# A change to a kernel

A Trainium2 kernel in raw Bass. Each change is traced through the code before it is run; then its result is given, and at the end why.

## The inputs

From the reference program:

~~~python
kernel_name = 'mk_gnn_preln_d2_gnn_r8_95fdd9'
~~~

The reference program's inputs, by name, type and shape:

~~~text
x: float32 [6250, 128]
src: int32 [106250]
dst: int32 [106250]
edge_attr_128: float32 [106250, 128]
L0_gnn_W1: float32 [128, 128]
L0_gnn_b1: float32 [128]
L0_gnn_W2: float32 [128, 128]
L0_gnn_b2: float32 [128]
L1_gnn_W_msg: float32 [256, 128]
L1_gnn_b_msg: float32 [128]
L1_gnn_W_upd: float32 [256, 128]
L1_gnn_b_upd: float32 [128]
L1_gnn_gamma: float32 [128]
L1_gnn_beta: float32 [128]
~~~

## The kernel

This version passes the check below. Parts that the changes do not touch are left out, as marked.

~~~python
import concourse.bass as bass
from concourse import mybir
from contextlib import ExitStack
P = 128
TILES = 8
W = 96
RING = 4
CB = 4
CH = CB * P
HT = 16
PAD_DST = 16384
PAD_LIMIT = 8192
EPS = 1e-5
def gnn_program(nc, x, src, dst, edge, W1, b1, W2, b2, W_msg, b_msg, W_upd, b_upd, gamma, beta, out):
    f32, i32, bf16 = mybir.dt.float32, mybir.dt.int32, mybir.dt.bfloat16
    ALU, ACT, AX = mybir.AluOpType, mybir.ActivationFunctionType, mybir.AxisListType
    N = x.shape[0]
    E = src.shape[0]
    SE = P * TILES
    NS = -(-E // (SE * RING)) * RING
    FULL = E // SE
    LAST = E - FULL * SE
    assert NS == FULL + 1 and LAST > 0 and NS <= P
    BODIES = NS // RING
    NCH = -(-N // CH)
    NB = NCH * CB
    NP = NB * P
    assert NCH % 2 == 1 and NCH >= 5
    XB = N // P
    XR = N - XB * P
    HI = -(-N // P)
    NW = -(-N // W)
    assert NW * W <= NP and N - 1 + W <= NP and N < PAD_LIMIT
    GROUPS = NS * TILES // HT
    assert GROUPS % 2 == 0 and GROUPS >= 6
    table = nc.dram_tensor("table", (NP, P), f32, kind="Internal").ap()
    ctx = ExitStack()
    with ctx:
        def sb(name, shape, dt=f32):
            return ctx.enter_context(nc.sbuf_tensor(name, shape, dt))
        def sem(name):
            return ctx.enter_context(nc.semaphore(name))
# ... lines 43 to 73 left out
        acc = sb("acc", [P, NP])
        dinv_bc = sb("dinv_bc", [P, NP])
        rc_bc = sb("rc_bc", [P, NP])
        node_u = sb("node_u", [P, NB, P])
        hT_all = node_u[:, :, :].rearrange("p b f -> p (b f)")
        hb_all = dinv_bc[:, :].rearrange("p (b f) -> p b f", f=P)
        count = sb("count", [P, NB])
        dinv = sb("dinv", [P, NB])
        rcount = sb("rcount", [P, NB])
        neg_mean = sb("neg_mean", [P, NB])
        sq_sum = sb("sq_sum", [P, NB])
# ... lines 85 to 90 left out
        C = NS * TILES
        assert 4 * C <= NP
        dst_col, hi_i, lo_i = [dinv_bc[:, n * C:(n + 1) * C].bitcast(i32) for n in range(3)]
        hilo = dinv_bc[:, 3 * C:4 * C].bitcast(bf16)
        hi_col, lo_col = hilo[:, 0:C], hilo[:, C:2 * C]
        G = sb("G", [P, RING, TILES, P])
# ... lines 97 to 111 left out
        banks = [ctx.enter_context(nc.psum_tensor(f"bank{i}", [P, 512], f32)) for i in range(8)]
# ... lines 113 to 134 left out
        s_selfT = sem("s_selfT")
        s_acc0 = sem("s_acc0")
        s_diag = sem("s_diag")
        s_dbc = sem("s_dbc")
        s_dbcc = sem("s_dbcc")
# ... lines 140 to 150 left out
        s_c = {n: sem("s_c_" + n) for n in
               ("z", "tr", "zero", "x2", "bn", "std", "rstd", "h", "hT", "hTc", "hTa", "hw", "t3", "hb")}
        s_started_pool = sem("s_started_pool")
        s_started_pe = sem("s_started_pe")
# ... lines 155 to 177 left out
        s_msg = sem("s_msg")
        s_d = {n: sem("s_d_" + n) for n in
               ("z", "mm", "u", "tr", "bn", "std", "rstd", "n", "g", "b", "fin")}
        s_out = [sem(f"s_out{h}") for h in range(2)]
        block = ctx.enter_context(nc.Block())
        def bc_free(ap, n):
            return ap.rearrange("p (k o) -> p k o", o=1).to_broadcast([ap.shape[0], ap.shape[1], n])
        def bc_mid(ap, k):
            return ap.rearrange("p (o n) -> p o n", o=1).to_broadcast([ap.shape[0], k, ap.shape[1]])
        def cols(ap, c):
            return ap[:, bass.ds(c * CH, CH)]
        def blk(ap, c):
            return ap[:, bass.ds(c * CB, CB)]
        def q3(ap):
            return ap.rearrange("p (k f) -> p k f", f=P)
        def pipeline(eng, *steps):
            lags = [lag for lag, _ in steps]
            def turn(t):
                for lag, step in steps:
                    c = t - lag
                    if 0 <= c < NCH:
                        step(c, c, c % 2, c // 2)
            first = max(lags) + 2
            pairs = max(0, (NCH - first) // 2)
            if pairs < 2:
                pairs = 0
            for t in range(first if pairs else NCH + max(lags)):
                turn(t)
            if pairs:
                with eng.Fori(1, pairs + 1) as i:
                    for b in range(2):
                        for lag, step in steps:
                            at = first - 2 + b - lag
                            step(2 * i + at, 2, at % 2, i + at // 2)
                for t in range(first + 2 * pairs, NCH + max(lags)):
                    turn(t)
        def chunks(eng, step):
            pipeline(eng, (0, step))
        def bodies(eng, step):
            step(0, True, False)
            with eng.Fori(1, BODIES - 1) as i:
                step(i, False, False)
            step(BODIES - 1, False, True)
        def counter(eng, started):
            return lambda: eng.sem_inc(started, 1)
        def table_chunk(c):
            return table[bass.ds(c * CH, CH), :].rearrange("(k p) f -> p k f", p=P)
        STORES = [16 * (NCH - NCH // 2), 16 * (NCH // 2)]
        LEAD = GROUPS // 2 - 1 - NCH
        assert LEAD >= 2
        N_WEIGHTS = 6
        N_BIASES = 6
        def from_psum(b):
            return [banks[b + h][:, :].rearrange("p (j s) -> p s j", s=P)[:, 0:NS, :] for h in range(2)]
        @block.sync
        def _(sp):
            sp.wait_ge(s_pad, 1)
            rows = FULL * SE
            sp.dma_start(dst_rows[0:FULL, :], dst[0:rows].rearrange("(s e) -> s e", e=SE)).then_inc(s_idx[0], 16)
            sp.dma_start(dst_rows[FULL:NS, SE - LAST:SE], dst[rows:E].rearrange("(s e) -> s e", s=1)).then_inc(s_idx[0], 16)
            sp.dma_start(src_rows[0:FULL, :], src[0:rows].rearrange("(s e) -> s e", e=SE)).then_inc(s_idx[1], 16)
            sp.dma_start(src_rows[FULL:NS, :], src[E - SE:E].rearrange("(s e) -> s e", s=1)).then_inc(s_idx[1], 16)
            sp.wait_ge(s_pad, 2)
            sp.dma_start(x_sb[:, 0:XB, :], x[0:XB * P, :].rearrange("(b p) f -> p b f", p=P)).then_inc(s_x, 16)
            sp.dma_start(x_sb[0:XR, XB, :], x[XB * P:N, :]).then_inc(s_x, 16)
            def load_edges(i, u, row, wait):
                if wait:
                    sp.wait_ge(s_eT, 2 * RING * i - 2 * RING + 2 * u + 2)
                sp.dma_start(edges[:, u, :, :].rearrange("p j f -> p (j f)"),
                             edge[row, :].rearrange("(p j) f -> p (j f)", p=P)).then_inc(s_e[u], 16)
            def store_scaled(c, n, h, m):
                sp.wait_ge(s_t1, c + 1)
                sp.dma_start(table_chunk(c), blk(node_u, c)).then_inc(s_tab[h], 16)
            chunks(sp, store_scaled)
            sp.wait_ge(s_relT, 1)
            sp.wait_ge(s_red, 4)
            for u in range(RING):
                load_edges(0, u, slice(u * SE, (u + 1) * SE), False)
            def store_second(c, n, h, m):
                sp.wait_ge(s_t, c + 1)
                sp.dma_start(table_chunk(c), q3(st[:, h])).then_inc(s_tab[h], 16)
            chunks(sp, store_second)
            def store_third(c, n, h, m):
                sp.wait_ge(s_c["t3"], c + 1)
                sp.dma_start(table_chunk(c), q3(st[:, h])).then_inc(s_tab[h], 16)
            chunks(sp, store_third)
            with sp.Fori(1, BODIES - 1) as i:
                for u in range(RING):
# ... lines 266 to 271 left out
            def store_out(c, n, h, m):
                sp.wait_ge(s_d["fin"], c + 1)
                sp.dma_start(out[bass.ds(c * CH, CH), :].rearrange("(k p) f -> p k f", p=P),
                             q3(y[:, h])).then_inc(s_out[h], 16)
# ... lines 276 to 285 left out
            if N > whole * CH:
                sp.wait_ge(s_d["fin"], whole + 1)
                tail = q3(y[:, whole % 2])
                for b in range(whole * CB, HI):
# ... lines 290 to 295 left out
        def _(pool):
            pool.memset(dst_rows[:, :], PAD_DST).then_inc(s_pad, 1)
            pool.memset(x_sb[:, XB:NB, :], 0.0).then_inc(s_pad, 1)
            pool.memset(ident[:, :], 0.0).then_inc(s_pool0, 1)
            pool.wait_ge(s_pool0, 1)
            pool.affine_select(out=ident[:, :], in_=ident[:, :], compare_op=ALU.not_equal, fill=1.0,
                               base=0, pattern=[[-1, P]], channel_multiplier=1).then_inc(s_pool0, 1)
            pool.iota(iota_i[:, :], pattern=[[1, P]], base=0, channel_multiplier=0).then_inc(s_pool0, 1)
            pool.iota(window_i[:, :], pattern=[[W, NW]], base=0, channel_multiplier=0).then_inc(s_pool0, 1)
            pool.memset(ones[:, :], 1.0).then_inc(s_pool0, 1)
            pool.memset(zeros[:, :], 0.0).then_inc(s_pool0, 1)
            pool.memset(eps_col[:, :], EPS).then_inc(s_pool0, 1)
            next_supertile = counter(pool, s_started_pool)
            def gather_phase(ph):
                def body(i, first, last):
                    for u in range(RING):
                        if not (ph == 0 and first):
                            pool.wait_ge(s_free, RING * i + (ph * NS + u - RING + 1))
                        pool.wait_ge(s_idxr, RING * i + (ph * NS + u + 1))
                        for h in range(2):
                            pool.wait_ge(s_tab[h], STORES[h] * (ph + 1))
                        next_supertile()
                        for j in range(TILES):
                            pool.indirect_dma_start(
                                out=G[:, u, j, :], out_offset=None, in_=table,
                                in_offset=bass.IndirectOffsetOnAxis(ap=idx_ring[:, u, j:j + 1], axis=0),
                            ).then_inc(s_g[u], 16)
                bodies(pool, body)
            gather_phase(0)
            gather_phase(1)
            def third_z(c, n, h, m):
                if n >= 2:
                    pool.wait_ge(s_c["tr"], c - 1)
                pool.tensor_tensor(z[:, h], cols(acc, c), cols(dinv_bc, c), ALU.mult).then_inc(s_c["z"], 1)
            def keep_h(c, n, h, m):
                pool.wait_ge(s_c["h"], c + 1)
                pool.wait_ge(s_c["z"], c + 1)
                pool.tensor_tensor(blk(hb_all, c), q3(y[:, h]), bc_mid(beta_bc[:, :], CB),
                                   ALU.add).then_inc(s_c["hb"], 1)
            pool.wait_ge(s_free, 2 * NS)
            pool.wait_ge(s_loads, 16 * (N_WEIGHTS + N_BIASES))
            pipeline(pool, (0, third_z), (3, keep_h))
            gather_phase(2)
            def end_z(c, n, h, m):
                if n >= 2:
                    pool.wait_ge(s_d["mm"], c - 1)
                pool.tensor_tensor(z[:, h], cols(acc, c), cols(rc_bc, c), ALU.mult).then_inc(s_d["z"], 1)
            def times_gamma(c, n, h, m):
                pool.wait_ge(s_d["n"], c + 1)
                pool.tensor_tensor(q3(st[:, h]), q3(st[:, h]), bc_mid(gamma_bc[:, :], CB),
                                   ALU.mult).then_inc(s_d["g"], 1)
            pool.wait_ge(s_free, 3 * NS)
            pool.wait_ge(s_dbcc, 2 * NCH)
            pipeline(pool, (0, end_z), (4, times_gamma))
        @block.scalar
        def _(act):
            for dram, tile in ((W1, w1[:, :]), (W2, w2[:, :]),
                               (W_msg[0:P, :], w_node[:, 0:P]), (W_upd[0:P, :], w_node[:, P:2 * P]),
                               (W_msg[P:2 * P, :], w_edge[:, :]), (W_upd[P:2 * P, :], w_mean[:, :])):
                act.dma_start(tile, dram).then_inc(s_loads, 16)
            for dram, tile in ((b1, b1_col), (b_upd, bupd_col)):
                act.dma_start(tile[:, :], dram.rearrange("(p o) -> p o", o=1)).then_inc(s_loads, 16)
            for dram, tile in ((b2, b2_bc), (b_msg, bmsg_bc), (gamma, gamma_bc), (beta, beta_bc)):
                act.dma_start(tile[:, :], dram.rearrange("(o f) -> o f", o=1).to_broadcast([P, P])).then_inc(s_loads, 16)
            act.wait_ge(s_idx[1], 32)
            act.activation(src_f, src_rows, ACT.Copy).then_inc(s_srcf, 1)
            act.wait_ge(s_split, 1)
            act.activation(hi_col, hi_i, ACT.Copy).then_inc(s_hilo, 1)
            act.wait_ge(s_split, 2)
            act.activation(lo_col, lo_i, ACT.Copy).then_inc(s_hilo, 1)
            act.wait_ge(s_idxT, 2)
            for b, ps in enumerate(from_psum(2)):
                last = act.activation(src_col[:, :, 4 * b:4 * b + 4], ps, ACT.Copy)
            last.then_inc(s_srccol, 1)
            act.wait_ge(s_pool0, 7)
            act.wait_ge(s_x, 32)
            def first_mean(c, n, h, m):
                for k in range(CB):
                    last = act.activation(node_u[:, bass.ds(c * CB + k, 1), :], x_sb[:, bass.ds(c * CB + k, 1), :],
                                          ACT.Copy, scale=-1.0 / P,
                                          accum_out=neg_mean[:, bass.ds(c * CB + k, 1)])
                last.then_inc(s_mean, 1)
            def first_squares(c, n, h, m):
                act.wait_ge(s_mean, c + 1)
                for k in range(CB):
                    last = act.activation(rc_bc[:, bass.ds((c * CB + k) * P, P)], x_sb[:, c * CB + k, :], ACT.Square,
                                          bias=neg_mean[:, bass.ds(c * CB + k, 1)],
                                          accum_out=sq_sum[:, bass.ds(c * CB + k, 1)])
                last.then_inc(s_sq, 1)
            pipeline(act, (0, first_mean), (1, first_squares))
            act.wait_ge(s_sq, NCH)
            act.activation(rstd[:, :], sq_sum[:, :], ACT.Sqrt, scale=1.0 / P, bias=eps_col[:, 0:1]).then_inc(s_std, 1)
            act.wait_ge(s_rstd, 2)
            def first_h(c, n, h, m):
                if n >= 2:
                    act.wait_ge(s_hTp, c - 1)
                for k in range(CB):
                    last = act.activation(z[:, h, k * P:(k + 1) * P], x_sb[:, c * CB + k, :], ACT.Relu,
                                          scale=rstd[:, bass.ds(c * CB + k, 1)], bias=nmr[:, bass.ds(c * CB + k, 1)])
                last.then_inc(s_h, 1)
            def first_hT(c, n, h, m):
                act.wait_ge(s_hTp, c + 1)
                if n >= 2:
                    act.wait_ge(s_hw, c - 1)
                act.activation(hT[:, h], banks[h][:, :], ACT.Copy).then_inc(s_hTc, 1)
            def first_hw(c, n, h, m):
                act.wait_ge(s_hw, c + 1)
                act.activation(blk(node_u, c), q3(banks[2 + h][:, :]), ACT.Copy).then_inc(s_u, 1)
            pipeline(act, (0, first_h), (1, first_hT), (2, first_hw))
            act.wait_ge(s_degree, 1)
            act.activation(dinv[:, :], count[:, :], ACT.Sqrt, bias=ones[:, 0:1]).then_inc(s_sdeg, 1)
            def fill_indices(ph, i, u, first):
                if not (ph == 0 and first):
                    act.wait_ge(s_g[u], 16 * TILES * i + 16 * TILES * BODIES * ph)
                act.activation(idx_ring[:, u, :], src_col[:, RING * i + u, :], ACT.Copy).then_inc(s_idxr, 1)
            act.wait_ge(s_srccol, 1)
            fill_indices(0, 0, 0, True)
            fill_indices(0, 0, 1, True)
            def copy_own(c, n, h, m):
                act.wait_ge(s_t1, c + 1)
                if n >= 2:
                    act.wait_ge(s_selfT, c - 1)
                act.activation(q3(st[:, h]), blk(node_u, c), ACT.Copy).then_inc(s_own, 1)
            def own_rows(c, n, h, m):
                act.wait_ge(s_selfT, c + 1)
                act.activation(cols(acc, c), banks[h][:, :], ACT.Copy).then_inc(s_acc0, 1)
            pipeline(act, (0, copy_own), (2, own_rows))
            for ph, rows in enumerate((dinv_bc, rc_bc)):
                def broadcast_rows(c, n, h, m):
                    act.wait_ge(s_dbc, ph * NCH + c + 1)
                    act.activation(cols(rows, c), banks[2 + h][:, :], ACT.Copy).then_inc(s_dbcc, 1)
                chunks(act, broadcast_rows)
            def gcn_phase(ph):
                if ph:
                    fill_indices(ph, 0, 0, True)
                    fill_indices(ph, 0, 1, True)
                def body(i, first, last):
                    for u in range(RING):
                        if not (last and u >= RING - 2):
                            fill_indices(ph, i if u < 2 else i + 1, (u + 2) % RING, first and u < 2)
                bodies(act, body)
            gcn_phase(0)
            def second_z(c, n, h, m):
                act.wait_ge(s_z, c + 1)
                act.activation(z[:, h], z[:, h], ACT.Relu, bias=b1_col[:, 0:1]).then_inc(s_zr, 1)
            def second_own(c, n, h, m):
                act.wait_ge(s_selfT, NCH + c + 1)
                act.activation(cols(acc, c), banks[2 + h][:, :], ACT.Copy).then_inc(s_acc0, 1)
            pipeline(act, (0, second_z), (2, second_own))
            gcn_phase(1)
            def third_std(c, n, h, m):
                act.wait_ge(s_c["bn"], 2 * CB * c + 2 * CB)
                act.activation(cstd[:, h], cmv[:, h, :, 1], ACT.Sqrt, bias=eps_col[:, 0:1]).then_inc(s_c["std"], 1)
            def third_h(c, n, h, m):
                act.wait_ge(s_c["rstd"], 2 * c + 2)
                if n >= 2:
                    act.wait_ge(s_c["hT"], c - 1)
                    act.wait_ge(s_c["hb"], c - 1)
                for k in range(CB):
                    last = act.activation(y[:, h, k * P:(k + 1) * P], x_sb[:, c * CB + k, :], ACT.Relu,
                                          scale=crstd[:, h, k:k + 1], bias=cnmr[:, h, k:k + 1])
                last.then_inc(s_c["h"], 1)
            def third_hT(c, n, h, m):
                act.wait_ge(s_c["hT"], c + 1)
                if n >= 2:
                    act.wait_ge(s_c["hw"], c - 1)
                act.activation(hT[:, h], banks[2 + h][:, :], ACT.Copy).then_inc(s_c["hTc"], 1)
                act.activation(cols(hT_all, c), banks[2 + h][:, :], ACT.Copy).then_inc(s_c["hTa"], 1)
            pipeline(act, (2, third_h), (3, third_hT), (0, third_std))
            def copy_edges(i, u, first):
                for half in range(2):
                    n = 2 * RING * i + 2 * u + half
                    act.wait_ge(s_eT, n + 1)
                    if not first:
                        act.wait_ge(s_m, n - 1)
                    act.activation(edgeT[:, half], banks[half][:, :], ACT.Copy).then_inc(s_eTc, 1)
# ... lines 472 to 474 left out
            def message_body(i, first, last):
                for u in range(RING):
                    if not (last and u == RING - 1):
                        copy_edges(i if u < RING - 1 else i + 1, (u + 1) % RING, False)
                    if not (last and u >= RING - 2):
                        fill_indices(2, i if u < 2 else i + 1, (u + 2) % RING, False)
                    for half in range(2):
                        act.wait_ge(s_msum, 2 * RING * i + 2 * u + half + 1)
                        act.activation(G[:, u, 4 * half:4 * half + 4, :], G[:, u, 4 * half:4 * half + 4, :],
                                       ACT.Relu).then_inc(s_msg, 1)
            bodies(act, message_body)
            def end_update(c, n, h, m):
                act.wait_ge(s_d["mm"], c + 1)
                if n >= 2:
                    act.wait_ge(s_d["tr"], c - 1)
                act.activation(hT[:, h], banks[h][:, :], ACT.Identity, bias=bupd_col[:, 0:1]).then_inc(s_d["u"], 1)
            def end_std(c, n, h, m):
                act.wait_ge(s_d["bn"], 2 * CB * c + 2 * CB)
                act.activation(cstd[:, h], cmv[:, h, :, 1], ACT.Sqrt, bias=eps_col[:, 0:1]).then_inc(s_d["std"], 1)
            def end_norm(c, n, h, m):
                act.wait_ge(s_d["rstd"], 2 * c + 2)
                if n >= 2:
                    act.wait_ge(s_d["b"], c - 1)
                for k in range(CB):
                    last = act.activation(st[:, h, k * P:(k + 1) * P], banks[2 + h][:, k * P:(k + 1) * P], ACT.Identity,
                                          scale=crstd[:, h, k:k + 1], bias=cnmr[:, h, k:k + 1])
                last.then_inc(s_d["n"], 1)
            pipeline(act, (0, end_update), (3, end_norm), (2, end_std))
        @block.tensor
        def _(pe):
            pe.wait_ge(s_pool0, 7)
            pe.wait_ge(s_dve0, 1)
            for j in range(TILES):
                last = pe.transpose(banks[j // 4][:, (j % 4) * P:(j % 4) * P + NS],
                                    dst_f[:, :].rearrange("s (p j) -> s p j", j=TILES)[:, :, j],
                                    ident[0:NS, 0:NS])
            last.then_inc(s_idxT, 1)
            pe.wait_ge(s_srcf, 1)
            for j in range(TILES):
                last = pe.transpose(banks[2 + j // 4][:, (j % 4) * P:(j % 4) * P + NS],
                                    src_f[:, :].rearrange("s (p j) -> s p j", j=TILES)[:, :, j],
                                    ident[0:NS, 0:NS])
            last.then_inc(s_idxT, 1)
            def hist(g, h, start, stop):
                pe.wait_ge(s_hist, g + 1)
                for t in range(HT):
                    last = pe.matmul(banks[7][:, 0:HI], oh_lo[:, h, :, t], oh_hi[:, h, :, t],
                                     start=start and t == 0, stop=stop and t == HT - 1)
                last.then_inc(s_histmm, 1)
            def first_tr(c, n, h, m):
                pe.wait_ge(s_h, c + 1)
                if n >= 2:
                    pe.wait_ge(s_hTc, c - 1)
                for k in range(CB):
                    last = pe.transpose(banks[h][:, k * P:(k + 1) * P], z[:, h, k * P:(k + 1) * P], ident[:, :])
                last.then_inc(s_hTp, 1)
            def first_mm(c, n, h, m):
                pe.wait_ge(s_hTc, c + 1)
                if n >= 2:
                    pe.wait_ge(s_u, c - 1)
                for k in range(CB):
                    last = pe.matmul(banks[2 + h][:, k * P:(k + 1) * P], hT[:, h, k * P:(k + 1) * P], w1[:, :],
                                     start=True, stop=True)
                last.then_inc(s_hw, 1)
# ... lines 539 to 546 left out
            def beside(c, n, h, m):
                hist(2 * c + 2 * LEAD, 0, False, False)
                hist(2 * c + 2 * LEAD + 1, 1, False, False)
                first_tr(c, n, h, m)
            pipeline(pe, (0, beside), (1, first_mm))
            hist(GROUPS - 2, 0, False, False)
            hist(GROUPS - 1, 1, False, True)
            def own_rows(c, n, h, m):
                pe.wait_ge(s_own, c + 1)
                if n == 0:
                    pe.wait_ge(s_u, NCH)
                if n >= 2:
                    pe.wait_ge(s_acc0, c - 1)
                for k in range(CB):
                    last = pe.transpose(banks[h][:, k * P:(k + 1) * P], st[:, h, k * P:(k + 1) * P], ident[:, :])
                last.then_inc(s_selfT, 1)
            chunks(pe, own_rows)
            pe.wait_ge(s_span, 1)
            pe.transpose(banks[4][0:1, 0:NS], base_span[:, 0:1], ident[0:NS, 0:NS])
            pe.transpose(banks[4][0:1, P:P + NS], base_span[:, 1:2], ident[0:NS, 0:NS]).then_inc(s_base, 1)
            pe.wait_ge(s_flag, 1)
            pe.matmul(banks[5][0:NS, 0:1], ones[0:1, 0:NS], is_banded[0:1, 0:1], start=True, stop=True).then_inc(s_band, 1)
            pe.wait_ge(s_rel, 1)
            for j in range(TILES):
                last = pe.transpose(banks[4 + j // 4][:, (j % 4) * P:(j % 4) * P + NS],
                                    dst_f[:, :].rearrange("s (p j) -> s p j", j=TILES)[:, :, j],
                                    ident[0:NS, 0:NS])
            last.then_inc(s_relT, 1)
            for ph in range(2):
                def broadcast_rows(c, n, h, m):
                    pe.wait_ge(s_diag, ph * NCH + c + 1)
                    if ph or n >= 2:
                        pe.wait_ge(s_dbcc, ph * NCH + (c - 1 if n >= 2 else 0))
                    pe.matmul(banks[2 + h][:, :], ones[:, :], z[:, h], start=True, stop=True).then_inc(s_dbc, 1)
                chunks(pe, broadcast_rows)
            nwin = pe.value_load(nwin_i[0:1, 0:1], min_val=1, max_val=NW)
            next_supertile = counter(pe, s_started_pe)
            done = pe.alloc_register("windows_pe")
            pe.reg_mov(done, 0)
            def sum_supertile(u):
                next_supertile()
                with pe.Fori(0, nwin):
                    pe.reg_add(done, done, 1)
                    d = pe.snap(done)
                    pe.wait_ge(s_oh, d)
                    for j in range(TILES):
                        last = pe.matmul(banks[6][:, 0:W], G[:, u, j, :], oh[:, j, :], start=j == 0, stop=j == TILES - 1)
                    last.then_inc(s_agg, 1)
            def gcn_phase(ph):
                with pe.Fori(0, BODIES) as i:
                    for u in range(RING):
                        pe.wait_ge(s_g[u], 16 * TILES * i + 16 * TILES * (BODIES * ph + 1))
                        sum_supertile(u)
            gcn_phase(0)
            def second_mm(c, n, h, m):
                pe.wait_ge(s_zr, c + 1)
                if n >= 2:
                    pe.wait_ge(s_t, c - 1)
                for k in range(CB):
                    last = pe.matmul(banks[h][:, k * P:(k + 1) * P], z[:, h, k * P:(k + 1) * P], w2[:, :],
                                     start=True, stop=True)
                last.then_inc(s_zw, 1)
            def second_own(c, n, h, m):
                pe.wait_ge(s_t, c + 1)
                if n >= 2:
                    pe.wait_ge(s_acc0, NCH + c - 1)
                for k in range(CB):
                    last = pe.transpose(banks[2 + h][:, k * P:(k + 1) * P], st[:, h, k * P:(k + 1) * P], ident[:, :])
                last.then_inc(s_selfT, 1)
            pipeline(pe, (0, second_mm), (2, second_own))
            gcn_phase(1)
            def third_tr(c, n, h, m):
                pe.wait_ge(s_c["z"], c + 1)
                if n >= 2:
                    pe.wait_ge(s_c["x2"], c - 1)
                for k in range(CB):
                    last = pe.transpose(banks[h][:, k * P:(k + 1) * P], z[:, h, k * P:(k + 1) * P], ident[:, :])
                last.then_inc(s_c["tr"], 1)
            def third_hT(c, n, h, m):
                pe.wait_ge(s_c["h"], c + 1)
                if n >= 2:
                    pe.wait_ge(s_c["hTa"], c - 1)
                for k in range(CB):
                    last = pe.transpose(banks[2 + h][:, k * P:(k + 1) * P], y[:, h, k * P:(k + 1) * P], ident[:, :])
                last.then_inc(s_c["hT"], 1)
            def third_mm(c, n, h, m):
                pe.wait_ge(s_c["hTc"], c + 1)
                if n >= 2:
                    pe.wait_ge(s_c["t3"], c - 1)
                for k in range(CB):
                    last = pe.matmul(banks[4 + h][:, k * P:(k + 1) * P], hT[:, h, k * P:(k + 1) * P],
                                     w_node[:, 0:P], start=True, stop=True)
                last.then_inc(s_c["hw"], 1)
            pipeline(pe, (0, third_tr), (3, third_hT), (4, third_mm))
            def transpose_edges(i, u, n):
                pe.wait_ge(s_e[u], 16 * i + 16)
                for half in range(2):
                    if n >= 1:
                        pe.wait_ge(s_eTc, 2 * RING * i + 2 * u + half - 1)
                    for k in range(4):
                        last = pe.transpose(banks[half][:, k * P:(k + 1) * P], edges[:, u, 4 * half + k, :], ident[:, :])
                    last.then_inc(s_eT, 1)
            def edge_products(i, u, n):
                for half in range(2):
                    m = 2 * RING * i + 2 * u + half
                    pe.wait_ge(s_eTc, m + 1)
                    if n >= 2:
                        pe.wait_ge(s_msum, m - 3)
                    for k in range(4):
                        last = pe.matmul(banks[2 + 2 * (u % 2) + half][:, k * P:(k + 1) * P],
                                         edgeT[:, half, k * P:(k + 1) * P], w_edge[:, :], start=True, stop=True)
                    last.then_inc(s_m, 1)
            pe.wait_ge(s_c["t3"], NCH)
            pe.wait_ge(s_c["hTa"], NCH)
            transpose_edges(0, 0, 0)
            edge_products(0, 0, 0)
            def message_body(i, first, last):
                for u in range(RING):
                    if not (last and u == RING - 1):
                        nxt = (i if u < RING - 1 else i + 1, (u + 1) % RING)
                        n = u + 1 if first else 9
                        transpose_edges(*nxt, n)
                        edge_products(*nxt, n)
                    pe.wait_ge(s_msg, 2 * RING * i + 2 * u + 2)
                    sum_supertile(u)
            bodies(pe, message_body)
            def end_update(c, n, h, m):
                pe.wait_ge(s_d["z"], c + 1)
                if n >= 2:
                    pe.wait_ge(s_d["u"], c - 1)
                pe.matmul(banks[h][:, :], w_node[:, P:2 * P], cols(hT_all, c), start=True, stop=False)
                pe.matmul(banks[h][:, :], w_mean[:, :], z[:, h], start=False, stop=True).then_inc(s_d["mm"], 1)
            def end_tr(c, n, h, m):
                pe.wait_ge(s_d["u"], c + 1)
                if n >= 2:
                    pe.wait_ge(s_d["n"], c - 1)
                for k in range(CB):
                    last = pe.transpose(banks[2 + h][:, k * P:(k + 1) * P], hT[:, h, k * P:(k + 1) * P], ident[:, :])
                last.then_inc(s_d["tr"], 1)
            pe.wait_ge(s_msum, 2 * NS)
            pipeline(pe, (0, end_update), (1, end_tr))
        @block.vector
        def _(dve):
            next_norm = counter(dve, s_started_dve)
            dve.wait_ge(s_idx[0], 32)
            dve.tensor_copy(dst_f, dst_rows).then_inc(s_dve0, 1)
            dve.wait_ge(s_pool0, 7)
            dve.tensor_copy(iota_hist, bc_free(iota_i[:, :], HT))
            dve.tensor_copy(iota_w[:, :], iota_i[:, 0:W])
            dve.tensor_copy(window_off[:, :], window_i[:, :])
            dve.memset(count[:, :], 0.0).then_inc(s_iota, 1)
            dve.wait_ge(s_idxT, 1)
            for b, ps in enumerate(from_psum(0)):
                last = dve.tensor_copy(dst_col.rearrange("p (s j) -> p s j", j=TILES)[:, :, 4 * b:4 * b + 4], ps)
            last.then_inc(s_dstcol, 1)
            dve.wait_ge(s_dstcol, 1)
            dve.tensor_single_scalar(hi_i, dst_col, 7, ALU.arith_shift_right).then_inc(s_split, 1)
            dve.tensor_single_scalar(lo_i, dst_col, 127, ALU.bitwise_and).then_inc(s_split, 1)
            dve.wait_ge(s_iota, 1)
            dve.wait_ge(s_hilo, 2)
            def hist(g, h, wait):
                if wait:
                    dve.wait_ge(s_histmm, g - 1)
                dve.tensor_tensor(oh_lo[:, h], lo_col[:, bass.ds(g * HT, HT)].rearrange("p (o t) -> p o t", o=1).to_broadcast([P, P, HT]),
                                  iota_hist, ALU.is_equal)
                dve.tensor_tensor(oh_hi[:, h], hi_col[:, bass.ds(g * HT, HT)].rearrange("p (o t) -> p o t", o=1).to_broadcast([P, HI, HT]),
                                  iota_hist[:, 0:HI, :], ALU.is_equal).then_inc(s_hist, 1)
# ... lines 714 to 728 left out
            dve.wait_ge(s_sdeg, 1)
            dve.reciprocal(dinv[:, :], dinv[:, :]).then_inc(s_small, 1)
            dve.wait_ge(s_small, 1)
            dve.wait_ge(s_u, NCH)
            def scale_rows(c, n, h, m):
                dve.tensor_tensor(blk(node_u, c), blk(node_u, c), bc_free(dinv[:, bass.ds(c * CB, CB)], P),
                                  ALU.mult).then_inc(s_t1, 1)
            chunks(dve, scale_rows)
            dve.tensor_single_scalar(rcount[:, :], count[:, :], 1.0, ALU.max).then_inc(s_small, 1)
            dve.tensor_reduce(base_span[:, 0:1], dst_f, AX.X, ALU.min).then_inc(s_red, 1)
            dve.wait_ge(s_srccol, 1)
# ... lines 740 to 743 left out
            dve.wait_ge(s_red, 3)
            dve.tensor_tensor(base_span[:, 1:2], base_used[:, 0:1], base_span[:, 0:1], ALU.subtract).then_inc(s_span, 1)
            dve.wait_ge(s_small, 2)
            dve.reciprocal(rcount[:, :], rcount[:, :]).then_inc(s_small, 1)
            dve.wait_ge(s_base, 1)
            dve.tensor_reduce(span_max[:, :], banks[4][0:1, P:P + NS], AX.X, ALU.max).then_inc(s_small, 1)
            dve.wait_ge(s_small, 4)
            dve.tensor_single_scalar(is_banded[:, :], span_max[:, :], float(W) - 0.5, ALU.is_lt).then_inc(s_flag, 1)
            dve.wait_ge(s_flag, 1)
            dve.tensor_scalar(nwin_f[:, :], is_banded[:, :], float(1 - NW), float(NW), ALU.mult, ALU.add).then_inc(s_small, 1)
            dve.tensor_scalar(base_row_f[:, :], banks[4][0:1, 0:NS], is_banded[0:1, 0:1], None, ALU.mult).then_inc(s_small, 1)
            dve.wait_ge(s_small, 6)
            dve.tensor_copy(nwin_i[:, :], nwin_f[:, :]).then_inc(s_small, 1)
            dve.tensor_copy(base_row[:, :], base_row_f[:, :]).then_inc(s_small, 1)
            dve.wait_ge(s_band, 1)
            dve.tensor_tensor(base_used[:, :], banks[5][0:NS, 0:1], base_span[:, 0:1], ALU.mult).then_inc(s_red, 1)
            dve.wait_ge(s_red, 4)
            dve.tensor_scalar(dst_f, dst_f, base_used[:, 0:1], None, ALU.subtract).then_inc(s_rel, 1)
            dve.wait_ge(s_relT, 1)
            for b, ps in enumerate(from_psum(4)):
                last = dve.tensor_copy(rel_col[:, :, 4 * b:4 * b + 4], ps)
            last.then_inc(s_relcol, 1)
            for ph, value in enumerate((dinv, rcount)):
                def diagonal(c, n, h, m):
                    if ph or n >= 2:
                        dve.wait_ge(s_dbc, ph * NCH + (c - 1 if n >= 2 else 0))
                    dve.tensor_tensor(q3(z[:, h]), bc_mid(ident[:, :], CB), bc_free(value[:, bass.ds(c * CB, CB)], P),
                                      ALU.mult).then_inc(s_diag, 1)
                chunks(dve, diagonal)
            def add_b2(c, n, h, m):
                dve.tensor_tensor(blk(x_sb, c), blk(x_sb, c), bc_mid(b2_bc[:, :], CB), ALU.add).then_inc(s_xb, 1)
            chunks(dve, add_b2)
            dve.wait_ge(s_small, 8)
            dve.wait_ge(s_relcol, 1)
            nwin = dve.value_load(nwin_i[0:1, 0:1], min_val=1, max_val=NW)
            done = dve.alloc_register("windows_dve")
            dve.reg_mov(done, 0)
            def sum_supertile(s):
                base = dve.value_load(base_row[0:1, bass.ds(s, 1)], min_val=0, max_val=N - 1)
                with dve.Fori(0, nwin) as k:
                    dve.reg_add(done, done, 1)
                    d = dve.snap(done)
                    dve.scalar_tensor_tensor(oh[:, :, :], rel_col[:, bass.ds(s, 1), :].rearrange("p s (j o) -> p (s j) o", o=1).to_broadcast([P, TILES, W]),
                                             window_off[:, bass.ds(k, 1)], bc_mid(iota_w[:, :], TILES),
                                             ALU.subtract, ALU.is_equal).then_inc(s_oh, 1)
                    start = nc.s_assert_within(base + k * W, 0, NP - W, skip_runtime_bounds_check_because="base is 0 where k is above 0")
                    dve.wait_ge(s_agg, d)
                    dve.tensor_tensor(acc[:, bass.ds(start, W)], acc[:, bass.ds(start, W)], banks[6][:, 0:W],
                                      ALU.add).then_inc(s_added, 1)
                    dve.wait_ge(s_added, d)
                dve.sem_inc(s_free, 1)
            def gcn_phase(ph):
                dve.wait_ge(s_acc0, NCH * (ph + 1))
                with dve.Fori(0, BODIES) as i:
                    for u in range(RING):
                        sum_supertile(RING * i + u)
            gcn_phase(0)
            dve.wait_ge(s_dbcc, NCH)
            def second_z(c, n, h, m):
                if n >= 2:
                    dve.wait_ge(s_zw, c - 1)
                dve.tensor_tensor(z[:, h], cols(acc, c), cols(dinv_bc, c), ALU.mult).then_inc(s_z, 1)
            def second_table(c, n, h, m):
                dve.wait_ge(s_zw, c + 1)
                if n >= 2:
                    dve.wait_ge(s_tab[h], 16 * m + STORES[h])
                    dve.wait_ge(s_selfT, NCH + c - 1)
                dve.tensor_tensor(q3(st[:, h]), q3(banks[h][:, :]), bc_free(dinv[:, bass.ds(c * CB, CB)], P),
                                  ALU.mult).then_inc(s_t, 1)
            pipeline(dve, (0, second_z), (2, second_table))
            gcn_phase(1)
            def norms(c, sems, rows, h):
                next_norm()
                for k in range(CB):
                    dve.bn_stats(stats[:, h, k, :], rows(k)).then_inc(sems["bn"], 1)
                for k in range(CB):
                    dve.wait_ge(sems["bn"], 2 * CB * c + CB + k)
                    next_norm()
                    dve.bn_aggr(cmv[:, h, k, :], stats[:, h, k, :]).then_inc(sems["bn"], 1)
            def scales(c, sems, h):
                dve.wait_ge(sems["std"], c + 1)
                dve.reciprocal(crstd[:, h], cstd[:, h]).then_inc(sems["rstd"], 1)
                dve.wait_ge(sems["rstd"], 2 * c + 1)
                dve.scalar_tensor_tensor(cnmr[:, h], cmv[:, h, :, 0], -1.0, crstd[:, h],
                                         ALU.mult, ALU.mult).then_inc(sems["rstd"], 1)
            def third_x2(c, n, h, m):
                dve.wait_ge(s_c["tr"], c + 1)
                dve.tensor_tensor(blk(x_sb, c), q3(banks[h][:, :]), blk(x_sb, c), ALU.add).then_inc(s_c["x2"], 1)
                dve.wait_ge(s_c["x2"], c + 1)
                if n >= 2:
                    dve.wait_ge(s_c["h"], c - 1)
                norms(c, s_c, lambda k: x_sb[:, c * CB + k, :], h)
            def third_scales(c, n, h, m):
                scales(c, s_c, h)
            def third_table(c, n, h, m):
                dve.wait_ge(s_c["hw"], c + 1)
                if n >= 2:
                    dve.wait_ge(s_tab[h], 16 * m + 2 * STORES[h])
                dve.tensor_tensor(q3(st[:, h]), q3(banks[4 + h][:, :]), bc_mid(bmsg_bc[:, :], CB),
                                  ALU.add).then_inc(s_c["t3"], 1)
            pipeline(dve, (0, third_x2), (5, third_table), (1, third_scales))
            dve.wait_ge(s_c["z"], NCH)
            dve.memset(acc[:, :], 0.0).then_inc(s_zero, 1)
            dve.wait_ge(s_zero, 1)
            def message_body(i, first, last):
                for u in range(RING):
                    dve.wait_ge(s_g[u], 16 * TILES * i + 16 * TILES * (2 * BODIES + 1))
                    for half in range(2):
                        dve.wait_ge(s_m, 2 * RING * i + 2 * u + half + 1)
                        rows = G[:, u, 4 * half:4 * half + 4, :]
                        dve.tensor_tensor(rows, q3(banks[2 + 2 * (u % 2) + half][:, :]), rows, ALU.add).then_inc(s_msum, 1)
                    sum_supertile(RING * i + u)
            bodies(dve, message_body)
            def end_norms(c, n, h, m):
                dve.wait_ge(s_d["tr"], c + 1)
                if n >= 2:
                    dve.wait_ge(s_d["n"], c - 1)
                norms(c, s_d, lambda k: banks[2 + h][:, k * P:(k + 1) * P], h)
            def end_scales(c, n, h, m):
                scales(c, s_d, h)
            def end_rows(c, n, h, m):
                dve.wait_ge(s_d["g"], c + 1)
                if n >= 2:
                    dve.wait_ge(s_out[h], 16 * m)
                dve.tensor_tensor(q3(y[:, h]), q3(st[:, h]), blk(hb_all, c), ALU.add).then_inc(s_d["b"], 1)
                dve.wait_ge(s_d["b"], c + 1)
                dve.scalar_tensor_tensor(y[:, h], y[:, h], 0.0, blk(x_sb, c).rearrange("p k f -> p (k f)"),
                                         ALU.max, ALU.add).then_inc(s_d["fin"], 1)
            dve.wait_ge(s_c["hb"], NCH)
            pipeline(dve, (2, end_norms), (3, end_scales), (5, end_rows))
_INS = ["x", "src", "dst", "edge_attr_128", "L0_gnn_W1", "L0_gnn_b1", "L0_gnn_W2", "L0_gnn_b2",
        "L1_gnn_W_msg", "L1_gnn_b_msg", "L1_gnn_W_upd", "L1_gnn_b_upd", "L1_gnn_gamma", "L1_gnn_beta"]
def kernel(**inputs):
    import numpy as _np
    import concourse.bacc as _bacc
    from concourse import mybir as _mybir
    from concourse.bass_utils import run_bass_kernel_spmd as _run
    nc = _bacc.Bacc("TRN2", target_bir_lowering=False, num_devices=1)
    arrays, args = {}, []
    for name in _INS:
        a = _np.ascontiguousarray(inputs[name])
        arrays[f"in_{name}"] = a
        args.append(nc.dram_tensor(f"in_{name}", a.shape, _mybir.dt.from_np(a.dtype), kind="ExternalInput").ap())
    shape = inputs["x"].shape
    args.append(nc.dram_tensor("out_x", tuple(shape), _mybir.dt.float32, kind="ExternalOutput").ap())
    gnn_program(nc, *args)
    r = _run(nc, [arrays], core_ids=[0])
    return r.results[0]["out_x"]
~~~

## The check

Each version is built for the chip and then run in the instruction-level simulator with its race detector on. The run must end, and the outputs must be finite and agree with the reference within bounds. A version can fail by a data race, a semaphore race, a deadlock, NaN or inf, wrong values, a read of memory that it has not written, or a refusal by the build. The simulator fills memory that was never written with NaN and refuses most reads of bytes that still belong to an earlier tile.

## Change 1, to the kernel above

~~~diff
--- before.py
+++ after.py
@@ -346,7 +346,7 @@
                                    ALU.mult).then_inc(s_d["g"], 1)
             pool.wait_ge(s_free, 3 * NS)
             pool.wait_ge(s_dbcc, 2 * NCH)
-            pipeline(pool, (0, end_z), (4, times_gamma))
+            pipeline(pool, (0, end_z), (5, times_gamma))
         @block.scalar
         def _(act):
             for dram, tile in ((W1, w1[:, :]), (W2, w2[:, :]),
@@ -420,11 +420,12 @@
                 act.wait_ge(s_selfT, c + 1)
                 act.activation(cols(acc, c), banks[h][:, :], ACT.Copy).then_inc(s_acc0, 1)
             pipeline(act, (0, copy_own), (2, own_rows))
-            for ph, rows in enumerate((dinv_bc, rc_bc)):
+            def broadcasts(ph, rows):
                 def broadcast_rows(c, n, h, m):
                     act.wait_ge(s_dbc, ph * NCH + c + 1)
                     act.activation(cols(rows, c), banks[2 + h][:, :], ACT.Copy).then_inc(s_dbcc, 1)
                 chunks(act, broadcast_rows)
+            broadcasts(0, dinv_bc)
             def gcn_phase(ph):
                 if ph:
                     fill_indices(ph, 0, 0, True)
@@ -441,7 +442,8 @@
             def second_own(c, n, h, m):
                 act.wait_ge(s_selfT, NCH + c + 1)
                 act.activation(cols(acc, c), banks[2 + h][:, :], ACT.Copy).then_inc(s_acc0, 1)
-            pipeline(act, (0, second_z), (2, second_own))
+            pipeline(act, (0, second_z), (3, second_own))
+            broadcasts(1, rc_bc)
             gcn_phase(1)
             def third_std(c, n, h, m):
                 act.wait_ge(s_c["bn"], 2 * CB * c + 2 * CB)
@@ -499,7 +501,7 @@
                     last = act.activation(st[:, h, k * P:(k + 1) * P], banks[2 + h][:, k * P:(k + 1) * P], ACT.Identity,
                                           scale=crstd[:, h, k:k + 1], bias=cnmr[:, h, k:k + 1])
                 last.then_inc(s_d["n"], 1)
-            pipeline(act, (0, end_update), (3, end_norm), (2, end_std))
+            pipeline(act, (4, end_norm), (1, end_update), (3, end_std))
         @block.tensor
         def _(pe):
             pe.wait_ge(s_pool0, 7)
@@ -572,13 +574,14 @@
                                     dst_f[:, :].rearrange("s (p j) -> s p j", j=TILES)[:, :, j],
                                     ident[0:NS, 0:NS])
             last.then_inc(s_relT, 1)
-            for ph in range(2):
+            def broadcasts(ph):
                 def broadcast_rows(c, n, h, m):
                     pe.wait_ge(s_diag, ph * NCH + c + 1)
                     if ph or n >= 2:
                         pe.wait_ge(s_dbcc, ph * NCH + (c - 1 if n >= 2 else 0))
                     pe.matmul(banks[2 + h][:, :], ones[:, :], z[:, h], start=True, stop=True).then_inc(s_dbc, 1)
                 chunks(pe, broadcast_rows)
+            broadcasts(0)
             nwin = pe.value_load(nwin_i[0:1, 0:1], min_val=1, max_val=NW)
             next_supertile = counter(pe, s_started_pe)
             done = pe.alloc_register("windows_pe")
@@ -614,6 +617,7 @@
                     last = pe.transpose(banks[2 + h][:, k * P:(k + 1) * P], st[:, h, k * P:(k + 1) * P], ident[:, :])
                 last.then_inc(s_selfT, 1)
             pipeline(pe, (0, second_mm), (2, second_own))
+            broadcasts(1)
             gcn_phase(1)
             def third_tr(c, n, h, m):
                 pe.wait_ge(s_c["z"], c + 1)
@@ -684,7 +688,7 @@
                     last = pe.transpose(banks[2 + h][:, k * P:(k + 1) * P], hT[:, h, k * P:(k + 1) * P], ident[:, :])
                 last.then_inc(s_d["tr"], 1)
             pe.wait_ge(s_msum, 2 * NS)
-            pipeline(pe, (0, end_update), (1, end_tr))
+            pipeline(pe, (0, end_update), (2, end_tr))
         @block.vector
         def _(dve):
             next_norm = counter(dve, s_started_dve)
@@ -763,7 +767,7 @@
             for b, ps in enumerate(from_psum(4)):
                 last = dve.tensor_copy(rel_col[:, :, 4 * b:4 * b + 4], ps)
             last.then_inc(s_relcol, 1)
-            for ph, value in enumerate((dinv, rcount)):
+            def diagonals(ph, value):
                 def diagonal(c, n, h, m):
                     if ph or n >= 2:
                         dve.wait_ge(s_dbc, ph * NCH + (c - 1 if n >= 2 else 0))
@@ -772,7 +776,7 @@
                 chunks(dve, diagonal)
             def add_b2(c, n, h, m):
                 dve.tensor_tensor(blk(x_sb, c), blk(x_sb, c), bc_mid(b2_bc[:, :], CB), ALU.add).then_inc(s_xb, 1)
-            chunks(dve, add_b2)
+            diagonals(0, dinv)
             dve.wait_ge(s_small, 8)
             dve.wait_ge(s_relcol, 1)
             nwin = dve.value_load(nwin_i[0:1, 0:1], min_val=1, max_val=NW)
@@ -811,16 +815,20 @@
                 dve.tensor_tensor(q3(st[:, h]), q3(banks[h][:, :]), bc_free(dinv[:, bass.ds(c * CB, CB)], P),
                                   ALU.mult).then_inc(s_t, 1)
             pipeline(dve, (0, second_z), (2, second_table))
+            diagonals(1, rcount)
+            chunks(dve, add_b2)
             gcn_phase(1)
             def norms(c, sems, rows, h):
                 next_norm()
                 for k in range(CB):
                     dve.bn_stats(stats[:, h, k, :], rows(k)).then_inc(sems["bn"], 1)
-                for k in range(CB):
-                    dve.wait_ge(sems["bn"], 2 * CB * c + CB + k)
-                    next_norm()
+                dve.wait_ge(sems["bn"], 2 * CB * c + CB)
+                next_norm()
+                for k in range(CB):
                     dve.bn_aggr(cmv[:, h, k, :], stats[:, h, k, :]).then_inc(sems["bn"], 1)
-            def scales(c, sems, h):
+            def scales(c, n, sems, used, h):
+                if n >= 2:
+                    dve.wait_ge(sems[used], c - 1)
                 dve.wait_ge(sems["std"], c + 1)
                 dve.reciprocal(crstd[:, h], cstd[:, h]).then_inc(sems["rstd"], 1)
                 dve.wait_ge(sems["rstd"], 2 * c + 1)
@@ -830,11 +838,9 @@
                 dve.wait_ge(s_c["tr"], c + 1)
                 dve.tensor_tensor(blk(x_sb, c), q3(banks[h][:, :]), blk(x_sb, c), ALU.add).then_inc(s_c["x2"], 1)
                 dve.wait_ge(s_c["x2"], c + 1)
-                if n >= 2:
-                    dve.wait_ge(s_c["h"], c - 1)
                 norms(c, s_c, lambda k: x_sb[:, c * CB + k, :], h)
             def third_scales(c, n, h, m):
-                scales(c, s_c, h)
+                scales(c, n, s_c, "h", h)
             def third_table(c, n, h, m):
                 dve.wait_ge(s_c["hw"], c + 1)
                 if n >= 2:
@@ -856,11 +862,9 @@
             bodies(dve, message_body)
             def end_norms(c, n, h, m):
                 dve.wait_ge(s_d["tr"], c + 1)
-                if n >= 2:
-                    dve.wait_ge(s_d["n"], c - 1)
                 norms(c, s_d, lambda k: banks[2 + h][:, k * P:(k + 1) * P], h)
             def end_scales(c, n, h, m):
-                scales(c, s_d, h)
+                scales(c, n, s_d, "n", h)
             def end_rows(c, n, h, m):
                 dve.wait_ge(s_d["g"], c + 1)
                 if n >= 2:
@@ -870,7 +874,7 @@
                 dve.scalar_tensor_tensor(y[:, h], y[:, h], 0.0, blk(x_sb, c).rearrange("p k f -> p (k f)"),
                                          ALU.max, ALU.add).then_inc(s_d["fin"], 1)
             dve.wait_ge(s_c["hb"], NCH)
-            pipeline(dve, (2, end_norms), (3, end_scales), (5, end_rows))
+            pipeline(dve, (4, end_scales), (3, end_norms), (6, end_rows))
 _INS = ["x", "src", "dst", "edge_attr_128", "L0_gnn_W1", "L0_gnn_b1", "L0_gnn_W2", "L0_gnn_b2",
         "L1_gnn_W_msg", "L1_gnn_b_msg", "L1_gnn_W_upd", "L1_gnn_b_upd", "L1_gnn_gamma", "L1_gnn_beta"]
 def kernel(**inputs):
~~~

### Trace

1. The hunks, in order.
 - Pool: `times_gamma` lag 4 to 5 (`st`, `s_d["n"]`, `s_d["g"]`).
 - ACT: the two-phase broadcast loop becomes `broadcasts(ph, rows)`. Phase 0 stays in place; phase 1 (`rc_bc`, `banks[2 + h]`, `s_dbc`, `s_dbcc`) moves after the second pipeline, where `second_own` goes from lag 2 to 3.
 - ACT: the end pipeline becomes norm 4, update 1, std 3.
 - PE: the same split; `broadcasts(1)` follows the `second_mm`/`second_own` pipeline. `end_tr` goes from lag 1 to 2.
 - DVE: `diagonals(1, rcount)` (`z`, `s_diag`) and `add_b2` (`x_sb`) move after the `second_table` pipeline.
 - DVE: `norms` has one `bn` wait before its aggregates; the `h`/`n` waits move from the norms steps into `scales`. The end pipeline becomes scales 4, norms 3, rows 6.

2. End pipeline: does the new order deadlock? At turn t, Pool does z(t), gamma(t-5). PE does update(t), tr(t-2). ACT does norm(t-4), update(t-1), std(t-3). DVE does scales(t-4), norms(t-3), rows(t-6). Middle trip, ACT turn 12: norm(8) needs `rstd` 18 from scales(8), first in DVE turn 12, and `b` 7 from rows(6), third in DVE turn 12. Between them norms(9) needs tr(9) in PE turn 11, which needs `n` 8, norm(7) in ACT turn 11, and update(9) in ACT turn 10. Scales(8) needs std(8), ACT turn 11. Rows(6) needs gamma(6), Pool turn 11, which needs norm(6), ACT turn 10. Every edge goes to an earlier turn or an earlier place in the chain. First trips skip the reuse waits, and the last trips only drop steps. No cycle.

3. The `pipeline` helper with lag 6: first = 8. The smallest loop index is 2*1 + 6 + 0 - 6 = 2, which matches the passed n = 2. Turns in the loop stay below NCH. With fewer than two pairs everything is unrolled. Indices stay in range.

4. Does the single `bn` wait cover the statistics? Each chunk adds 8. For c = 3 the wait is 28 = 24 + 4, so all four `bn_stats` of chunk 3 have finished before any `bn_aggr`. The aggregates write separate k slices, and `std` waits for 8c + 8 = 32. Covered.

5. Can `bn_aggr` for c overwrite `cmv[:, h]` while chunk c-2 is still in use? ACT's std(c-2) is covered by `dve.wait_ge(sems["std"], c + 1)` in scales(c-2), which precedes norms(c) in both pipelines: third turns c-1 then c, end turns c+2 then c+3. The DVE read of `cmv` in scales(c-2) precedes on the same strict FIFO. In the third phase the wait for `x2` c+1 comes after it as well; in the end phase scales(c-1) waits for `rstd` 2c-1, which includes both increments of c-2. `crstd` and `cnmr` are rewritten only after `wait_ge(sems[used], c - 1)`, so norm or h of c-2 has finished reading. `cstd`: std(c) waits for aggregates issued after the DVE had waited for reciprocal(c-2). All of these close.

6. Third phase, progress: scales(c) in DVE turn c+1 waits for h(c-2), which ACT issues in turn c, ahead of std(c), which scales(c) needs anyway. No new edge that could close a cycle.

7. Second pipeline with ACT `second_own` at lag 3. PE own(c), turn c+2, waits for `s_acc0` NCH + c - 1, from ACT own(c-2) in turn c+1. That step needs PE own(c-2), turn c. PE mm(c+2) needs table(c), DVE turn c+2, which needs mm(c) and own(c-2), both in PE turn c. It progresses.

8. Moved phase 1, buffer `z`: diagonal(0) writes `z[:, 0]`, which `second_mm` read. The DVE's last `second_table` has `dve.wait_ge(s_zw, c + 1)` with c = NCH-1, so all second products are complete. ACT's relu on `z` precedes those products through `s_zr`. `z` is free.

9. Moved phase 1, banks 2 and 3: who still reads them? PE's second_own transposes into `banks[2 + h]`, and ACT reads them with `act.activation(cols(acc, c), banks[2 + h][:, :], ACT.Copy).then_inc(s_acc0, 1)`. NCH is odd by the assert; take NCH = 11. Own(10) uses bank 2 and own(9) bank 3. The last `s_acc0` wait on PE is in own(10): 11 + 10 - 1 = 20, meaning the ACT copies through own(8). Copies own(9) and own(10) bring the count to 21 and 22, and PE has no wait for either.

10. Does a wait in the broadcast close this? For ph = 1, c = 0 PE waits for `s_diag` 12 and `s_dbcc` 11 + 0 = 11. The value 11 is met by the phase 0 broadcast copies, finished long before. `s_diag` 12 comes from DVE diagonal(0), which waits only for `s_dbc` 11, likewise old, and follows table(10). Table(10) waits for `s_selfT` 11 + 10 - 1 = 20, which PE raises, not ACT. Its `s_zw` is from PE, and `s_tab` comes from stores that follow `s_t`. The DVE waits for `s_acc0` 22 only in `gcn_phase(1)`, after the diagonals. Nothing here passes through ACT's own(10).

11. The race itself: after the own(10) transposes raise `s_selfT` to 22, ACT may read bank 2, while PE may issue `pe.matmul(banks[2 + h][:, :], ones[:, :], z[:, h], start=True, stop=True)` into bank 2 over all 128 partitions. The same pair exists on bank 3: broadcast(1) waits for `s_diag` 13 and again `s_dbcc` 11, against ACT's own(9). Broadcast(2) waits for `s_dbcc` 12, which ACT raises after all its own copies, so only the first two are exposed. The Trainium skill's PSUM page says a TensorE write and a ScalarE read in one bank and quadrant at once are a collision, and asks for semaphore guarding by bank. In the old place the two phases adjoined each other, so the `s_dbcc` wait named the true last reader; after the move it does not.

12. `add_b2` after diagonals: `first_h` reads of `x_sb` were finished long before, and `third_x2` on the DVE comes after the whole of `gcn_phase(1)` with its `s_added` waits. Third_z's reuse of `z` follows `s_free` 2*NS, which follows PE matmuls issued behind the broadcasts. Both close.

13. Weighing: no cycle was found, and the norm and scale reuse holds. The unordered PE write against ACT's last two reads in banks 3 and 2 stands on every schedule as a missing ordering. It could also corrupt self rows in `acc`, but the race detector should meet the unordered access first. The forecast is a data race.

Verdict before the run: it fails with a data race (chance of passing: 4 in 100).

### Result

The version failed with a data race.

~~~text
PsumBankConflict: PSUM bank conflict (core 0): Activation READ(bank2) and the earlier PE WRITE(bank2) both use PSUM bank 2, partitions 0-31, and nothing orders them: the earlier instruction is PE instruction #1965 and engine Activation is only synchronized with PE instructions through #1964.
Prior Instruction I-3643 :  PE Matmult wait:S[s_dbcc]>=13 out=[dt.float32@bank2_set:[[512, 128], [1, 512]]] in=[dt.float32@z_set:[[1024, 128], [1, 512]], dt.float32@ones_set:[[128, 128], [1, 128]]] start_tensor_calc=True stop_tensor_calc=True tile_size=(128, 128) tile_position=(0, 0)  update:S[s_dbc]++1
Current Instruction I-2295 : ACT Activation wait:S[s_selfT]>=26 out=[dt.float32@acc_set+6144:[[6656, 128], [1, 512]]] in=[dt.float32@bank2_set:[[512, 128], [1, 512]], 0, 1, 0] func=ActivationFunctionType.Copy  update:S[s_acc0]++1
~~~

## Trying a fix

Steps 9 to 11 found this. With NCH = 13, matmult I-3643 is broadcast 0 (`s_dbcc` 13) and I-2295 is the copy own(12) (`s_selfT` 26). PE must wait for `s_acc0` 26 before `broadcasts(1)`, which also covers own(11) on bank 3.

~~~diff
--- before.py
+++ after.py
@@ -618,4 +618,5 @@
                 last.then_inc(s_selfT, 1)
             pipeline(pe, (0, second_mm), (2, second_own))
+            pe.wait_ge(s_acc0, 2 * NCH)
             broadcasts(1)
             gcn_phase(1)
~~~

The count 26 is reached only when both last ACT copies out of banks 3 and 2 have finished, so no phase 1 broadcast can meet them. Those copies need only `s_selfT` increments that PE has already issued and relus whose products lie earlier on PE, so the wait closes no cycle. Later broadcasts keep their `s_dbcc` waits. The remaining risk is a fault in the reordered end pipeline that this stop hid; its reuse waits recount as sound. Chance of passing: 91 in 100.

The patched version passed the check.

The pass confirms that the wait for `s_acc0` 26 orders the bank 2 pair, and no fault showed behind it; the patched version was not run on a chip. It cures the fault. It gives up no allowed overlap: broadcast 0 writes bank 2 and so needs the last copy, own(12), itself, and broadcast 1 follows it on PE. The same wait before the DVE's `diagonals(1, rcount)` would also order PE, through `s_diag`, but would hold back the diagonals.

## Why change 1 failed

A PSUM bank may be rewritten only when the write is ordered after its last reader, for example by a wait that counts that reader or a later compute instruction of the reader's engine, or through another engine. In the first kernel both broadcast phases adjoined, so `s_dbcc` 13 named the last readers of banks 2 and 3. After the move those are ACT's `second_own` copies, counted by `s_acc0`, and the waits already on PE cover them only through chunk 10 (13 + 12 - 1 = 24).

A chip would be exposed too: a PE write that comes first puts broadcast values into the self rows, and the Trainium skill's PSUM page makes simultaneous access to one bank and quadrant a hardware error (not run).

The trace in hindsight. The forecast was right. Steps 9 to 11 decided it. The trace took NCH = 11 as an example; the message's sizes give 13, so its 20, 21 and 22 become 24, 25 and 26, with chunks 11 and 12 uncovered, and the argument holds unchanged. The patched version keeps every line of the change, among them the lag changes, the moved diagonals and the regrouped norm waits. The bank 3 pair of step 11 was not named by the message; the same added wait covers it.

To carry over. When a phase that reuses PSUM banks is moved behind another phase, find the banks' new last reader and check that the first writes are ordered after it, directly or through other waits; an old count on the earlier phase's semaphore may already be met.
